# A change to a kernel

A Trainium2 kernel in Tile for eight cores. Each change is traced through the code before it is run; then its result is given, and at the end why.

## The inputs

From the reference program:

~~~python
kernel_name = 'mk_xattn_ffn_d1_seqx_r8_38d9ca'
~~~

The reference program's inputs, by name, type and shape, before any split over the cores:

~~~text
x: bfloat16 [8, 256, 256]
ctx_2048: bfloat16 [8, 1601, 256]
L0_xattn_W_fc: bfloat16 [256, 256]
L0_xattn_b_fc: bfloat16 [256]
L0_xattn_W_q: bfloat16 [256, 256]
L0_xattn_b_q: bfloat16 [256]
L0_xattn_W_k: bfloat16 [256, 256]
L0_xattn_b_k: bfloat16 [256]
L0_xattn_W_v: bfloat16 [256, 256, 1, 1]
L0_xattn_b_v: bfloat16 [256]
L0_ffn_gate_w: bfloat16 [256, 8]
L0_ffn_base_gate_up: bfloat16 [256, 1024]
L0_ffn_base_down: bfloat16 [512, 256]
L0_ffn_expert_gate_up: bfloat16 [8, 256, 1024]
L0_ffn_expert_down: bfloat16 [8, 512, 256]
~~~

## The kernel

This version passes the check below.

~~~python
import concourse.tile as tile
from concourse import bass, mybir
from concourse.masks import make_identity
F32 = mybir.dt.float32
BF = mybir.dt.bfloat16
FH = mybir.dt.float16
I32 = mybir.dt.int32
ACT = mybir.ActivationFunctionType
OP = mybir.AluOpType
AX = mybir.AxisListType
P = 128
NK = 1601
NT = 13
NP = NT * P
CH = [(0, 3), (3, 7), (7, 11), (11, 13)]
NSUB = 384
H = 16
DG = 16
E = 8
MARGIN = 65.0
CORES = ("core_a", "core_b", "hbm")
def input_shard_spec():
    return {"x": (CORES, None, None), "ctx_2048": (CORES, None, None)}
def ktile(j):
    return (j * P, min(P, NK - j * P))
class Kern:
    def __init__(self, tc, ins, outs):
        self.tc, self.nc, self.ins, self.out = tc, tc.nc, ins, outs[0]
    def load(self):
        nc, ins, sb = self.nc, self.ins, self.const
        x, ctx = ins["x"], ins["ctx_2048"]
        row = lambda n: ins[n][:].rearrange("(o f) -> o f", o=1)
        def rows(n, eng, part=1):
            t = sb.tile([part, 256], BF, name=n)
            eng.dma_start(out=t[:], in_=row(n) if part == 1 else row(n).broadcast_to([part, 256]))
            return t
        def w2(n, eng):
            w = sb.tile([P, 2, 256], BF, name=n)
            src = ins["L0_xattn_" + n]
            src = src[:, :, 0, 0] if n == "W_v" else src[:, :]
            eng.dma_start(out=w[:], in_=src.rearrange("(t p) f -> p t f", p=P))
            return w
        self.c, self.w = [], {}
        for a, (j0, j1) in enumerate(CH):
            self.c.append(sb.tile([P, j1 - j0, 256], BF, name=f"c{a}"))
        self.x = sb.tile([P, 2, 256], BF, name="x_sb")
        def cload(a):
            j0, j1 = CH[a]
            full = min(j1 * P, NK) // P - j0
            nc.sync.dma_start(out=self.c[a][:, 0:full, :], in_=ctx[0, j0 * P : (j0 + full) * P].rearrange("(j p) f -> p j f", p=P))
            if (j0 + full) < j1:
                nc.sync.dma_start(out=self.c[a][: NK - (j0 + full) * P, full, :], in_=ctx[0, (j0 + full) * P : NK])
        cload(0)
        self.w["W_fc"] = w2("W_fc", nc.scalar)
        nc.scalar.dma_start(out=self.x[:], in_=x[0].rearrange("(t p) f -> p t f", p=P))
        self.bfr = rows("L0_xattn_b_fc", nc.gpsimd)
        self.bkr = rows("L0_xattn_b_k", nc.gpsimd)
        self.bqr = rows("L0_xattn_b_q", nc.gpsimd)
        self.w["W_k"] = w2("W_k", nc.sync)
        self.w["W_q"] = w2("W_q", nc.scalar)
        cload(1)
        cload(2)
        cload(3)
        self.w["W_v"] = w2("W_v", nc.sync)
        self.bfb = sb.tile([P, 256], BF, name="bfb")
        nc.sync.dma_start(out=self.bfb[:], in_=row("L0_xattn_b_fc").broadcast_to([P, 256]))
        self.bvb = rows("L0_xattn_b_v", nc.sync, P)
        self.gw = sb.tile([64, 4, E], BF, name="gw")
        nc.sync.dma_start(out=self.gw[:], in_=ins["L0_ffn_gate_w"][:, :].rearrange("(c p) e -> p c e", p=64))
        self.wgu, self.wd = [], []
        for e in range(E + 1):
            gu = ins["L0_ffn_base_gate_up"][:, :] if e == 0 else ins["L0_ffn_expert_gate_up"][e - 1]
            dn = ins["L0_ffn_base_down"][:, :] if e == 0 else ins["L0_ffn_expert_down"][e - 1]
            a = sb.tile([P, 4, 512], BF, name=f"wgu{e}")
            for half in range(2):
                nc.sync.dma_start(out=a[64 * half : 64 * half + 64], in_=gu[:, 512 * half : 512 * half + 512].rearrange("(c p) f -> p c f", p=64))
            b = sb.tile([P, 4, 256], BF, name=f"wd{e}")
            nc.sync.dma_start(out=b[:], in_=dn.rearrange("(c p) f -> p c f", p=P))
            self.wgu.append(a)
            self.wd.append(b)
    def consts(self):
        nc, sb = self.nc, self.const
        self.idb = sb.tile([P, P], BF, name="idb")
        make_identity(nc, self.idb[:])
        self.idh = sb.tile([P, P], FH, name="idh")
        nc.gpsimd.tensor_copy(out=self.idh[:], in_=self.idb[:])
        self.one = sb.tile([1, 1], BF, name="one")
        nc.vector.memset(self.one[:], 1.0)
        self.wqT = sb.tile([P, 2, H, 32], BF, name="wqT")
        self.wkT = sb.tile([P, 2, H, 32], BF, name="wkT")
        nc.vector.memzero(self.wkT[:])
        nc.gpsimd.memzero(self.wqT[:])
        self.pm = sb.tile([P, 2], F32, name="pm")
        nc.vector.memset(self.pm[:], 0.0)
        for j in range(4):
            nc.vector.memset(self.pm[32 * j : 32 * j + 32, j % 2 : j % 2 + 1], 0.25)
        self.bpad = sb.tile([1, 2, H, 32], BF, name="bpad")
        nc.vector.memzero(self.bpad[:])
        nc.vector.memset(self.bpad[:, 0, :, 16:17], 1.0)
        self.Mp = sb.tile([P, 2, 4, 320], FH, name="Mp")
        nc.gpsimd.memzero(self.Mp[:])
        self.V = [sb.tile([P, H, 17], FH, name=f"V{j}") for j in range(NT)]
        nc.gpsimd.memset(self.V[NT - 1][:], 0.0)
        for j in range(NT):
            n = min(P, NK - j * P)
            nc.gpsimd.memset(self.V[j][:n, :, 16:17], 1.0)
        self.kT = [sb.tile([P, NP], FH, name=f"kT{g}") for g in range(4)]
        for g in range(4):
            nc.gpsimd.memset(self.kT[g][:, NK:NP], 0.0)
    def wtrans(self, n, dst, padded, eng):
        nc = self.nc
        ps = self.p1.tile([P, 2, 256], BF, name="p1")
        for ic in range(2):
            for oc in range(2):
                nc.tensor.transpose(ps[:, ic, oc * P : (oc + 1) * P], self.w[n][:, oc, ic * P : (ic + 1) * P], self.idb[:])
        if padded:
            o, i = dst[:].rearrange("p c h d -> p (c h) d")[:, :, 0:16], ps[:].rearrange("p c (h d) -> p (c h) d", d=16)
        else:
            o, i = dst[:], ps[:]
        if eng == "v":
            nc.vector.tensor_copy(out=o, in_=i)
        else:
            nc.scalar.copy(o, i)
    def biascols(self):
        nc, sb = self.nc, self.const
        for k, r in ((0, self.bkr), (1, self.bqr)):
            nc.gpsimd.tensor_copy(out=self.bpad[:, k, :, 0:16], in_=r[:].rearrange("p (h d) -> p h d", d=16))
        ps = self.p1.tile([P, 10], F32, name="p1")
        for oc in range(2):
            nc.tensor.matmul(ps[:, 8 + oc : 9 + oc], lhsT=self.bfr[:, oc * P : (oc + 1) * P], rhs=self.one[:], start=True, stop=True)
        for k in range(2):
            for g in range(4):
                nc.tensor.matmul(ps[:, k * 4 + g : k * 4 + g + 1], lhsT=self.bpad[:, k, g * 4 : g * 4 + 4, :].rearrange("p h d -> p (h d)"), rhs=self.one[:], start=True, stop=True)
        self.bc = sb.tile([P, 10], F32, name="bc")
        nc.vector.tensor_copy(out=self.bc[:], in_=ps[:])
    def rsqrt(self, v, nm):
        nc, sb = self.nc, self.small
        y = sb.tile([P, 1], F32, name=nm + "y")
        t = sb.tile([P, 1], F32, name=nm + "t")
        nc.vector.tensor_single_scalar(out=t[:].bitcast(I32), in_=v.bitcast(I32), scalar=1, op=OP.logical_shift_right)
        nc.vector.tensor_scalar(out=y[:].bitcast(I32), in0=t[:].bitcast(I32), scalar1=-1.0, scalar2=1597463007.0, op0=OP.mult, op1=OP.add)
        for _ in range(3):
            nc.vector.scalar_tensor_tensor(out=t[:], in0=y[:], scalar=v, in1=y[:], op0=OP.mult, op1=OP.mult)
            nc.vector.tensor_scalar(out=t[:], in0=t[:], scalar1=-0.5, scalar2=1.5, op0=OP.mult, op1=OP.add)
            nc.vector.tensor_mul(out=y[:], in0=y[:], in1=t[:])
        return y
    def stats(self, src, nm):
        nc, sb = self.nc, self.small
        mv = sb.tile([P, 2], F32, name=nm + "mv")
        st = sb.tile([P, 6], F32, name=nm + "st")
        nc.vector.bn_stats(out=st[:], in_=src)
        nc.vector.bn_aggr(out=mv[:], in_=st[:])
        nc.vector.tensor_scalar(out=mv[:, 1:2], in0=mv[:, 1:2], scalar1=1e-5, scalar2=None, op0=OP.add)
        return mv
    def query(self):
        nc, sb = self.nc, self.const
        r = sb.tile([P, 2, 256], FH, name="r")
        mvs = [self.stats(self.x[:, t, :], f"l1{t}") for t in range(2)]
        sd = self.small.tile([P, 2], F32, name="sd")
        for t in range(2):
            nc.scalar.activation(sd[:, t : t + 1], mvs[t][:, 1:2], ACT.Sqrt)
        nc.vector.reciprocal(out=sd[:], in_=sd[:])
        for t in range(2):
            nc.vector.tensor_scalar(out=r[:, t, :], in0=self.x[:, t, :], scalar1=mvs[t][:, 0:1], scalar2=sd[:, t : t + 1], op0=OP.subtract, op1=OP.mult)
        ps = self.p1.tile([P, 2, 256], FH, name="p1")
        for c in range(2):
            for t in range(2):
                nc.tensor.transpose(ps[:, c, t * P : (t + 1) * P], r[:, t, c * P : (c + 1) * P], self.idh[:])
        rT = sb.tile([P, 2, 256], FH, name="rT")
        nc.vector.tensor_copy(out=rT[:], in_=ps[:])
        refT = sb.tile([P, 2, 256], FH, name="refT")
        for oc in range(2):
            ps = self.p1.tile([P, 256], F32, name="p1")
            for ic in range(2):
                nc.tensor.matmul(ps[:], lhsT=self.wfT[:, ic, oc * P : (oc + 1) * P], rhs=rT[:, ic, :], start=ic == 0, stop=ic == 1)
            nc.scalar.activation(refT[:, oc, :], ps[:], ACT.Relu, bias=self.bc[:, 8 + oc : 9 + oc])
        self.q0 = []
        for g in range(4):
            ps = self.p1.tile([P, 256], F32, name="p1")
            for c in range(2):
                nc.tensor.matmul(ps[:], lhsT=self.wqT[:, c, g * 4 : g * 4 + 4, :].rearrange("p h d -> p (h d)"), rhs=refT[:, c, :], start=c == 0, stop=c == 1)
            q = sb.tile([P, 2, 2, P], FH, name=f"q0{g}")
            for b in range(2):
                nc.vector.tensor_scalar(out=q[:, :, b, :], in0=ps[:].rearrange("p (t q) -> p t q", t=2), scalar1=self.bc[:, 4 + g : 5 + g], scalar2=self.pm[:, b : b + 1], op0=OP.add, op1=OP.mult)
            self.q0.append(q)
        self.rT = rT
    def residual(self):
        nc, sb = self.nc, self.const
        self.xr = []
        for t in range(2):
            ps = self.p1.tile([P, 256], F32, name="p1")
            for c in range(2):
                nc.tensor.matmul(ps[:], lhsT=self.rT[:, c, t * P : (t + 1) * P], rhs=self.wfT[:, c, :], start=c == 0, stop=c == 1)
            xb = sb.tile([P, 256], F32, name=f"xb{t}")
            nc.gpsimd.tensor_add(out=xb[:], in0=self.x[:, t, :], in1=self.bvb[:])
            xr = sb.tile([P, 256], F32, name=f"xr{t}")
            nc.vector.tensor_add(out=xr[:], in0=ps[:], in1=self.bfb[:])
            nc.vector.scalar_tensor_tensor(out=xr[:], in0=xr[:], scalar=0.0, in1=xb[:], op0=OP.max, op1=OP.add)
            self.xr.append(xr)
    def keys(self, a):
        nc, sb = self.nc, self.const
        j0, j1 = CH[a]
        k0, n = j0 * P, min(j1 * P, NK) - j0 * P
        cT = sb.tile([P, 2, 512], BF, name=f"cT{a}")
        ps = self.aff.tile([P, 2, 1024], BF, name="aff")
        for c in range(2):
            for j in range(j1 - j0):
                w = min(P, n - j * P)
                nc.tensor.transpose(ps[:, c, j * P : j * P + w], self.c[a][:w, j, c * P : (c + 1) * P], self.idb[:w, :w])
            if a > 0 or c == 0:
                nc.vector.tensor_copy(out=cT[:, c, :n], in_=ps[:, c, :n])
            else:
                nc.scalar.copy(cT[:, c, :n], ps[:, c, :n])
        sT = sb.tile([P, 2, 512], FH, name=f"supT{a}")
        ps = self.aff.tile([P, 2, 512], F32, name="aff")
        for oc in range(2):
            for ic in range(2):
                nc.tensor.matmul(ps[:, oc, :n], lhsT=self.wfT[:, ic, oc * P : (oc + 1) * P], rhs=cT[:, ic, :n], start=ic == 0, stop=ic == 1)
            if oc == 0:
                nc.scalar.activation(sT[:, oc, :n], ps[:, oc, :n], ACT.Relu, bias=self.bc[:, 8 + oc : 9 + oc])
            else:
                nc.vector.tensor_scalar(out=sT[:, oc, :n], in0=ps[:, oc, :n], scalar1=self.bc[:, 8 + oc : 9 + oc], scalar2=0.0, op0=OP.add, op1=OP.max)
        self.supT.append(sT)
        for g in range(4):
            self.kgroup(a, g, g % 2 == 0 and a < 2)
    def kgroup(self, a, g, act):
        nc = self.nc
        j0, j1 = CH[a]
        k0, n = j0 * P, min(j1 * P, NK) - j0 * P
        ps = self.p1.tile([P, 512], F32, name="p1")
        for c in range(2):
            nc.tensor.matmul(ps[:, :n], lhsT=self.wkT[:, c, g * 4 : g * 4 + 4, :].rearrange("p h d -> p (h d)"), rhs=self.supT[a][:, c, :n], start=c == 0, stop=c == 1)
        if act:
            nc.scalar.activation(self.kT[g][:, k0 : k0 + n], ps[:, :n], ACT.Identity, bias=self.bc[:, g : g + 1])
        else:
            nc.vector.tensor_scalar(out=self.kT[g][:, k0 : k0 + n], in0=ps[:, :n], scalar1=self.bc[:, g : g + 1], scalar2=None, op0=OP.add)
    def values(self, a):
        nc = self.nc
        j0, j1 = CH[a]
        for j in range(j0, j1, 2):
            ps = self.p1.tile([P, 2, 256], F32, name="p1")
            for jj in range(j, min(j + 2, j1)):
                w = min(P, NK - jj * P)
                for c in range(2):
                    nc.tensor.matmul(ps[:w, jj - j, :], lhsT=self.supT[a][:, c, (jj - j0) * P : (jj - j0) * P + w], rhs=self.wvT[:, c, :], start=c == 0, stop=c == 1)
                nc.vector.tensor_copy(out=self.V[jj][:w, :, 0:16], in_=ps[:w, jj - j, :].rearrange("p (h d) -> p h d", d=16))
    def shift(self, t, g, nsub):
        nc = self.nc
        nm = self.small.tile([P, 2, 2], F32, name="nm", bufs=4)
        for b in range(2):
            pr = [self.p1.tile([P, 512], F32, name="p1") for r in range(2)]
            for r in range(2):
                s = slice(64 * r, 64 * r + 64)
                nc.tensor.matmul(pr[r][:, :nsub], lhsT=self.q0[g][s, t, b, :], rhs=self.kT[g][s, :nsub], start=True, stop=True)
            for r in range(2):
                nc.vector.tensor_reduce(out=nm[:, b, r : r + 1], in_=pr[r][:, :nsub], axis=AX.X, op=OP.max, negate=True)
        nc.vector.tensor_scalar(out=self.Mp[:, t, g, :].rearrange("p (b x) -> p b x", b=2)[:, :, 16:128:64], in0=nm[:], scalar1=-MARGIN, scalar2=None, op0=OP.add)
        ps = self.p1.tile([P, 2, P], FH, name="p1")
        for b in range(2):
            nc.tensor.transpose(ps[:, b, :], self.Mp[:, t, g, b * P : (b + 1) * P], self.idh[:])
        qb = self.const.tile([P, 2, P], FH, name=f"qb{t}{g}")
        nc.vector.tensor_add(out=qb[:], in0=ps[:], in1=self.q0[g][:, t, :, :])
        return qb
    def scores(self, t, g, qb):
        nc = self.nc
        pt = self.work.tile([P, NT, 4, P], BF, name="pt", bufs=3)
        for j0 in range(0, NT, 2):
            nj = min(2, NT - j0)
            ps = self.aff.tile([P, 2, 2, 256], F32, name="aff")
            for j in range(j0, j0 + nj):
                for r in range(2):
                    s = slice(64 * r, 64 * r + 64)
                    nc.tensor.matmul(ps[:, r, j - j0, :], lhsT=self.kT[g][s, j * P : (j + 1) * P], rhs=qb[s].rearrange("p b q -> p (b q)"), start=True, stop=True)
            nc.scalar.activation(pt[:, j0 : j0 + nj].rearrange("p k (r b) q -> p r k (b q)", r=2), ps[:, :, :nj, :], ACT.Exp)
        return pt
    def weigh(self, t, g, pt):
        nc = self.nc
        acc = [self.p1.tile([P, 4, 17], F32, name="p1") for r in range(2)]
        for j in range(NT):
            for h in range(4):
                for r in range(2):
                    s = slice(64 * r, 64 * r + 64)
                    nc.tensor.matmul(acc[r][:, h, :], lhsT=pt[s, j, h, :], rhs=self.V[j][s, g * 4 + h, :], start=(j == 0 and h == 0), stop=(j == NT - 1), skip_group_check=True)
        rec = self.small.tile([P, 4], F32, name="rec", bufs=4)
        at = self.small.tile([P, 4, 17], F32, name="at", bufs=2)
        nc.vector.tensor_copy(out=at[:], in_=acc[0][:])
        nc.vector.tensor_add(out=at[:], in0=at[:], in1=acc[1][:])
        nc.gpsimd.tensor_copy(out=self.S[:, t, g * 4 : g * 4 + 4], in_=at[:, :, 16])
        nc.vector.reciprocal(out=rec[:], in_=at[:, :, 16])
        nc.vector.tensor_mul(out=at[:, :, 0:16], in0=at[:, :, 0:16], in1=rec[:].unsqueeze(2).to_broadcast([P, 4, 16]))
        nc.vector.tensor_add(out=self.x1[t][:, g * 64 : (g + 1) * 64].rearrange("p (h d) -> p h d", d=16), in0=at[:, :, 0:16], in1=self.xr[t][:, g * 64 : (g + 1) * 64].rearrange("p (h d) -> p h d", d=16))
    def route(self, t):
        nc, sb = self.nc, self.small
        mv = self.stats(self.x1[t][:], f"l2{t}")
        y = self.rsqrt(mv[:, 1:2], f"r2{t}")
        h = self.work.tile([P, 4, 2, 64], FH, name="h", bufs=2)
        nc.vector.tensor_scalar(out=h[:], in0=self.x1[t][:].rearrange("p (c k) -> p c k", c=4).unsqueeze(2).to_broadcast([P, 4, 2, 64]), scalar1=mv[:, 0:1], scalar2=y[:, 0:1], op0=OP.subtract, op1=OP.mult)
        ps = self.p1.tile([P, 4, P], FH, name="p1")
        for c in range(4):
            nc.tensor.transpose(ps[:, c, :], h[:, c].rearrange("p a k -> p (a k)"), self.idh[:])
        hT = self.work.tile([P, 4, P], FH, name="hT", bufs=2)
        nc.vector.tensor_copy(out=hT[:], in_=ps[:])
        ps = self.p1.tile([P, E], F32, name="p1")
        for c in range(4):
            nc.tensor.matmul(ps[:], lhsT=hT[0:64, c, :], rhs=self.gw[:, c, :], start=c == 0, stop=c == 3)
        lg = sb.tile([P, E], F32, name=f"lg{t}")
        nc.vector.tensor_copy(out=lg[:], in_=ps[:])
        m8 = sb.tile([P, 8], F32, name=f"m8{t}")
        nc.vector.max(out=m8[:], in_=lg[:])
        nm = sb.tile([P, 1], F32, name=f"nm1{t}")
        nc.vector.tensor_scalar(out=nm[:], in0=m8[:, 0:1], scalar1=-1.0, scalar2=None, op0=OP.mult)
        ex = sb.tile([P, E], F32, name=f"ex{t}")
        nc.scalar.activation(ex[:], lg[:], ACT.Exp, bias=nm[:])
        cm = sb.tile([P, E], F32, name=f"cm{t}")
        sm = sb.tile([P, 1], F32, name=f"sm{t}")
        nc.vector.scalar_tensor_tensor(out=cm[:], in0=lg[:], scalar=m8[:, 1:2], in1=ex[:], op0=OP.is_ge, op1=OP.mult, accum_out=sm[:])
        nc.vector.reciprocal(out=sm[:], in_=sm[:])
        nc.vector.tensor_scalar(out=cm[:], in0=cm[:], scalar1=sm[:, 0:1], scalar2=0.5 if t == 0 else 1.0, op0=OP.mult, op1=OP.mult)
        return hT, cm
    def expert(self, t, e, hT, cm):
        nc = self.nc
        gp = [self.p1.tile([P, 4, P], F32, name="p1") for r in range(2)]
        for i in range(4):
            for c in range(4):
                for r in range(2):
                    s = slice(64 * r, 64 * r + 64)
                    nc.tensor.matmul(gp[r][:, i, :], lhsT=self.wgu[e][s, c, i * P : (i + 1) * P], rhs=hT[s, c, :], start=c == 0, stop=c == 3)
        ac = self.work.tile([P, 4, P], BF, name="ac", bufs=2)
        if t == 0:
            th = self.work.tile([P, 4, P], BF, name="th", bufs=2)
            nc.scalar.activation(th[:], gp[0][:], ACT.Tanh, scale=0.5)
            a = self.work.tile([P, 4, P], F32, name="a", bufs=2)
            nc.vector.scalar_tensor_tensor(out=a[:], in0=th[:], scalar=1.0, in1=gp[0][:], op0=OP.add, op1=OP.mult)
        else:
            a = self.work.tile([P, 4, P], F32, name="a", bufs=2)
            nc.scalar.activation(a[:], gp[0][:], ACT.Silu)
        nc.vector.tensor_mul(out=ac[:], in0=a[:], in1=gp[1][:])
        y = [self.p1.tile([P, 256], F32, name="p1") for r in range(2)]
        for i in range(4):
            for r in range(2):
                s = slice(64 * r, 64 * r + 64)
                nc.tensor.matmul(y[r][:], lhsT=ac[s, i, :], rhs=self.wd[e][s, i, :], start=i == 0, stop=i == 3)
        sc = (0.5 if t == 0 else 1.0) if e == 0 else cm[:, e - 1 : e]
        for r in range(2):
            out = self.o[:, t, :] if e == E and r == 1 else self.x1[t][:]
            nc.vector.scalar_tensor_tensor(out=out, in0=y[r][:], scalar=sc, in1=self.x1[t][:], op0=OP.mult, op1=OP.add)
    def run(self):
        tc, nc = self.tc, self.nc
        from contextlib import ExitStack
        with ExitStack() as es:
            self.const = es.enter_context(tc.sbuf_pool(name="const", bufs=1))
            self.work = es.enter_context(tc.sbuf_pool(name="work", bufs=2))
            self.small = es.enter_context(tc.sbuf_pool(name="small", bufs=2))
            self.aff = es.enter_context(tc.psum_pool(name="aff", bufs=2))
            self.p1 = es.enter_context(tc.psum_pool(name="p1", bufs=4))
            self.load()
            self.consts()
            sb = self.const
            self.wfT = sb.tile([P, 2, 256], BF, name="wfT")
            self.wvT = sb.tile([P, 2, 256], BF, name="wvT")
            self.S = sb.tile([P, 2, H], F32, name="S")
            self.x1 = [sb.tile([P, 256], F32, name=f"x1{t}") for t in range(2)]
            self.o = sb.tile([P, 2, 256], BF, name="o")
            self.supT = []
            self.wtrans("W_fc", self.wfT, False, "v")
            self.wtrans("W_k", self.wkT, True, "v")
            self.biascols()
            self.keys(0)
            self.wtrans("W_q", self.wqT, True, "s")
            self.query()
            steps = [(t, g) for t in range(2) for g in range(4)]
            qb = {(0, 0): self.shift(0, 0, NSUB)}
            for a in range(1, 4):
                self.keys(a)
            pts = {}
            pts[0, 0] = self.scores(0, 0, qb[0, 0])
            self.wtrans("W_v", self.wvT, False, "v")
            qb[0, 1] = self.shift(0, 1, NSUB)
            for a in range(4):
                self.values(a)
            self.residual()
            experts = []
            for i, (t, g) in enumerate(steps):
                if i + 1 < len(steps):
                    pts[steps[i + 1]] = self.scores(*steps[i + 1], qb[steps[i + 1]])
                    if i + 2 < len(steps):
                        qb[steps[i + 2]] = self.shift(*steps[i + 2], NSUB)
                self.weigh(t, g, pts[t, g])
                if g == 3:
                    hT, cm = self.route(t)
                    for e in range(E + 1):
                        self.expert(t, e, hT, cm)
            every = sb.tile([P, 8, 512], BF, name="every")
            with tc.collective(replica_groups=[list(range(8))], shared_outs=[every[:]], sems=1) as cc:
                (recv,) = cc.sems
                cc.remote_dma_broadcast_einops(every[:], self.o[:].rearrange("p t f -> p (t f)"), remote_sem=recv, repeat="R p f -> S p R f")
                cc.wait_inc(recv, 16, acquire=[every[:]])
            nc.sync.dma_start(out=self.out[:, :, :].rearrange("r (t p) f -> p r t f", p=P), in_=every[:].rearrange("p r (t f) -> p r t f", t=2))
def kernel(tc, ins, outs):
    Kern(tc, ins, outs).run()
~~~

## The check

Each version is built for the chip and then run in the instruction-level simulator with its race detector on. The run must end, and the outputs must be finite and agree with the reference within bounds. A version can fail by a data race, a semaphore race, a deadlock, NaN or inf, wrong values, a read of memory that it has not written, or a refusal by the build. The simulator fills memory that was never written with NaN and refuses most reads of bytes that still belong to an earlier tile. Tile gives a tile its slot at its first write; tiles of one tag take their slots in the order in which the code first writes them, while other ready work may be reordered; a deadlock over slots is found when the kernel is built. The race detector takes semaphore waits and drains, with what follows from them, as order. Queue order serves between TensorE's matmuls and transposes, except in the row-tile case below; on another engine it does not order a compute instruction's write after an earlier compute instruction's read, whatever the distance. It also counts as data races, when nothing orders them, two engines on one PSUM bank and 32-partition quadrant, reads included; two matmuls from different row tiles of one tiling mode into one bank and quadrant; and two Pool instructions in which different Q7 cores both read or both write the same 16 partitions, the cores being counted from each operand's start partition. A wait on an engine's compute instruction covers its earlier compute instructions. Most reads of SBUF or PSUM bytes last written under another tensor's name are refused, padding included.

## Change 1, to the kernel above

~~~diff
--- before.py
+++ after.py
@@ -26,6 +26,17 @@
 class Kern:
     def __init__(self, tc, ins, outs):
         self.tc, self.nc, self.ins, self.out = tc, tc.nc, ins, outs[0]
+    def bank(self, shape, dt):
+        n = self.turn[self.tick % len(self.turn)]
+        self.tick += 1
+        return self.ps[n].tile(shape, dt, name=n)
+    def warm(self, n):
+        nc = self.nc
+        z = self.const.tile([P, 512], BF, name="zeros")
+        nc.vector.memset(z[:], 0.0)
+        ps = self.bank([P, 512], F32)
+        for _ in range(n):
+            nc.tensor.matmul(ps[:], lhsT=z[:, 0:P], rhs=z[:], start=True, stop=True)
     def load(self):
         nc, ins, sb = self.nc, self.ins, self.const
         x, ctx = ins["x"], ins["ctx_2048"]
@@ -109,7 +120,7 @@
             nc.gpsimd.memset(self.kT[g][:, NK:NP], 0.0)
     def wtrans(self, n, dst, padded, eng):
         nc = self.nc
-        ps = self.p1.tile([P, 2, 256], BF, name="p1")
+        ps = self.bank([P, 2, 256], BF)
         for ic in range(2):
             for oc in range(2):
                 nc.tensor.transpose(ps[:, ic, oc * P : (oc + 1) * P], self.w[n][:, oc, ic * P : (ic + 1) * P], self.idb[:])
@@ -125,7 +136,7 @@
         nc, sb = self.nc, self.const
         for k, r in ((0, self.bkr), (1, self.bqr)):
             nc.gpsimd.tensor_copy(out=self.bpad[:, k, :, 0:16], in_=r[:].rearrange("p (h d) -> p h d", d=16))
-        ps = self.p1.tile([P, 10], F32, name="p1")
+        ps = self.bank([P, 10], F32)
         for oc in range(2):
             nc.tensor.matmul(ps[:, 8 + oc : 9 + oc], lhsT=self.bfr[:, oc * P : (oc + 1) * P], rhs=self.one[:], start=True, stop=True)
         for k in range(2):
@@ -162,7 +173,7 @@
         nc.vector.reciprocal(out=sd[:], in_=sd[:])
         for t in range(2):
             nc.vector.tensor_scalar(out=r[:, t, :], in0=self.x[:, t, :], scalar1=mvs[t][:, 0:1], scalar2=sd[:, t : t + 1], op0=OP.subtract, op1=OP.mult)
-        ps = self.p1.tile([P, 2, 256], FH, name="p1")
+        ps = self.bank([P, 2, 256], FH)
         for c in range(2):
             for t in range(2):
                 nc.tensor.transpose(ps[:, c, t * P : (t + 1) * P], r[:, t, c * P : (c + 1) * P], self.idh[:])
@@ -170,25 +181,28 @@
         nc.vector.tensor_copy(out=rT[:], in_=ps[:])
         refT = sb.tile([P, 2, 256], FH, name="refT")
         for oc in range(2):
-            ps = self.p1.tile([P, 256], F32, name="p1")
+            ps = self.bank([P, 256], F32)
             for ic in range(2):
                 nc.tensor.matmul(ps[:], lhsT=self.wfT[:, ic, oc * P : (oc + 1) * P], rhs=rT[:, ic, :], start=ic == 0, stop=ic == 1)
             nc.scalar.activation(refT[:, oc, :], ps[:], ACT.Relu, bias=self.bc[:, 8 + oc : 9 + oc])
-        self.q0 = []
-        for g in range(4):
-            ps = self.p1.tile([P, 256], F32, name="p1")
-            for c in range(2):
-                nc.tensor.matmul(ps[:], lhsT=self.wqT[:, c, g * 4 : g * 4 + 4, :].rearrange("p h d -> p (h d)"), rhs=refT[:, c, :], start=c == 0, stop=c == 1)
-            q = sb.tile([P, 2, 2, P], FH, name=f"q0{g}")
-            for b in range(2):
-                nc.vector.tensor_scalar(out=q[:, :, b, :], in0=ps[:].rearrange("p (t q) -> p t q", t=2), scalar1=self.bc[:, 4 + g : 5 + g], scalar2=self.pm[:, b : b + 1], op0=OP.add, op1=OP.mult)
-            self.q0.append(q)
-        self.rT = rT
+        self.rT, self.refT = rT, refT
+    def qgroup(self, g):
+        nc = self.nc
+        ps = self.bank([P, 256], F32)
+        for c in range(2):
+            nc.tensor.matmul(ps[:], lhsT=self.wqT[:, c, g * 4 : g * 4 + 4, :].rearrange("p h d -> p (h d)"), rhs=self.refT[:, c, :], start=c == 0, stop=c == 1)
+        qs = self.small.tile([P, 256], FH, name="qs")
+        nc.vector.tensor_scalar(out=qs[:], in0=ps[:], scalar1=self.bc[:, 4 + g : 5 + g], scalar2=None, op0=OP.add)
+        q = self.const.tile([P, 2, 2, P], FH, name=f"q0{g}")
+        for b in range(2):
+            eng = nc.vector if g == 0 else nc.gpsimd
+            eng.tensor_scalar(out=q[:, :, b, :], in0=qs[:].rearrange("p (t q) -> p t q", t=2), scalar1=self.pm[:, b : b + 1], scalar2=None, op0=OP.mult)
+        self.q0.append(q)
     def residual(self):
         nc, sb = self.nc, self.const
         self.xr = []
         for t in range(2):
-            ps = self.p1.tile([P, 256], F32, name="p1")
+            ps = self.bank([P, 256], F32)
             for c in range(2):
                 nc.tensor.matmul(ps[:], lhsT=self.rT[:, c, t * P : (t + 1) * P], rhs=self.wfT[:, c, :], start=c == 0, stop=c == 1)
             xb = sb.tile([P, 256], F32, name=f"xb{t}")
@@ -197,37 +211,30 @@
             nc.vector.tensor_add(out=xr[:], in0=ps[:], in1=self.bfb[:])
             nc.vector.scalar_tensor_tensor(out=xr[:], in0=xr[:], scalar=0.0, in1=xb[:], op0=OP.max, op1=OP.add)
             self.xr.append(xr)
-    def keys(self, a):
+    def sup(self, a):
         nc, sb = self.nc, self.const
         j0, j1 = CH[a]
-        k0, n = j0 * P, min(j1 * P, NK) - j0 * P
+        n = min(j1 * P, NK) - j0 * P
         cT = sb.tile([P, 2, 512], BF, name=f"cT{a}")
-        ps = self.aff.tile([P, 2, 1024], BF, name="aff")
-        for c in range(2):
-            for j in range(j1 - j0):
-                w = min(P, n - j * P)
+        ps = self.bank([P, 2, 512], BF)
+        for j in range(j1 - j0):
+            w = min(P, n - j * P)
+            for c in range(2):
                 nc.tensor.transpose(ps[:, c, j * P : j * P + w], self.c[a][:w, j, c * P : (c + 1) * P], self.idb[:w, :w])
-            if a > 0 or c == 0:
-                nc.vector.tensor_copy(out=cT[:, c, :n], in_=ps[:, c, :n])
-            else:
-                nc.scalar.copy(cT[:, c, :n], ps[:, c, :n])
+        nc.vector.tensor_copy(out=cT[:, :, :n], in_=ps[:, :, :n])
         sT = sb.tile([P, 2, 512], FH, name=f"supT{a}")
-        ps = self.aff.tile([P, 2, 512], F32, name="aff")
+        ps = self.ps["aff"].tile([P, 2, 512], F32, name="aff")
         for oc in range(2):
             for ic in range(2):
                 nc.tensor.matmul(ps[:, oc, :n], lhsT=self.wfT[:, ic, oc * P : (oc + 1) * P], rhs=cT[:, ic, :n], start=ic == 0, stop=ic == 1)
-            if oc == 0:
-                nc.scalar.activation(sT[:, oc, :n], ps[:, oc, :n], ACT.Relu, bias=self.bc[:, 8 + oc : 9 + oc])
-            else:
-                nc.vector.tensor_scalar(out=sT[:, oc, :n], in0=ps[:, oc, :n], scalar1=self.bc[:, 8 + oc : 9 + oc], scalar2=0.0, op0=OP.add, op1=OP.max)
+        nc.scalar.activation(sT[:, 0, :n], ps[:, 0, :n], ACT.Relu, bias=self.bc[:, 8:9])
+        nc.vector.tensor_scalar(out=sT[:, 1, :n], in0=ps[:, 1, :n], scalar1=self.bc[:, 9:10], scalar2=0.0, op0=OP.add, op1=OP.max)
         self.supT.append(sT)
-        for g in range(4):
-            self.kgroup(a, g, g % 2 == 0 and a < 2)
-    def kgroup(self, a, g, act):
+    def kgroup(self, a, g, act=False):
         nc = self.nc
         j0, j1 = CH[a]
         k0, n = j0 * P, min(j1 * P, NK) - j0 * P
-        ps = self.p1.tile([P, 512], F32, name="p1")
+        ps = self.bank([P, 512], F32)
         for c in range(2):
             nc.tensor.matmul(ps[:, :n], lhsT=self.wkT[:, c, g * 4 : g * 4 + 4, :].rearrange("p h d -> p (h d)"), rhs=self.supT[a][:, c, :n], start=c == 0, stop=c == 1)
         if act:
@@ -238,44 +245,48 @@
         nc = self.nc
         j0, j1 = CH[a]
         for j in range(j0, j1, 2):
-            ps = self.p1.tile([P, 2, 256], F32, name="p1")
-            for jj in range(j, min(j + 2, j1)):
+            ps = self.bank([P, 2, 256], F32)
+            js = range(j, min(j + 2, j1))
+            for jj in js:
                 w = min(P, NK - jj * P)
                 for c in range(2):
                     nc.tensor.matmul(ps[:w, jj - j, :], lhsT=self.supT[a][:, c, (jj - j0) * P : (jj - j0) * P + w], rhs=self.wvT[:, c, :], start=c == 0, stop=c == 1)
+            for jj in js:
+                w = min(P, NK - jj * P)
                 nc.vector.tensor_copy(out=self.V[jj][:w, :, 0:16], in_=ps[:w, jj - j, :].rearrange("p (h d) -> p h d", d=16))
     def shift(self, t, g, nsub):
         nc = self.nc
         nm = self.small.tile([P, 2, 2], F32, name="nm", bufs=4)
         for b in range(2):
-            pr = [self.p1.tile([P, 512], F32, name="p1") for r in range(2)]
+            pr = [self.bank([P, 512], F32) for r in range(2)]
             for r in range(2):
                 s = slice(64 * r, 64 * r + 64)
                 nc.tensor.matmul(pr[r][:, :nsub], lhsT=self.q0[g][s, t, b, :], rhs=self.kT[g][s, :nsub], start=True, stop=True)
             for r in range(2):
                 nc.vector.tensor_reduce(out=nm[:, b, r : r + 1], in_=pr[r][:, :nsub], axis=AX.X, op=OP.max, negate=True)
         nc.vector.tensor_scalar(out=self.Mp[:, t, g, :].rearrange("p (b x) -> p b x", b=2)[:, :, 16:128:64], in0=nm[:], scalar1=-MARGIN, scalar2=None, op0=OP.add)
-        ps = self.p1.tile([P, 2, P], FH, name="p1")
+        ps = self.bank([P, 2, P], FH)
         for b in range(2):
             nc.tensor.transpose(ps[:, b, :], self.Mp[:, t, g, b * P : (b + 1) * P], self.idh[:])
         qb = self.const.tile([P, 2, P], FH, name=f"qb{t}{g}")
         nc.vector.tensor_add(out=qb[:], in0=ps[:], in1=self.q0[g][:, t, :, :])
-        return qb
-    def scores(self, t, g, qb):
-        nc = self.nc
-        pt = self.work.tile([P, NT, 4, P], BF, name="pt", bufs=3)
-        for j0 in range(0, NT, 2):
-            nj = min(2, NT - j0)
-            ps = self.aff.tile([P, 2, 2, 256], F32, name="aff")
-            for j in range(j0, j0 + nj):
-                for r in range(2):
-                    s = slice(64 * r, 64 * r + 64)
-                    nc.tensor.matmul(ps[:, r, j - j0, :], lhsT=self.kT[g][s, j * P : (j + 1) * P], rhs=qb[s].rearrange("p b q -> p (b q)"), start=True, stop=True)
-            nc.scalar.activation(pt[:, j0 : j0 + nj].rearrange("p k (r b) q -> p r k (b q)", r=2), ps[:, :, :nj, :], ACT.Exp)
-        return pt
-    def weigh(self, t, g, pt):
-        nc = self.nc
-        acc = [self.p1.tile([P, 4, 17], F32, name="p1") for r in range(2)]
+        self.qb[t, g] = qb
+    def unit(self, t, g, j0):
+        nc = self.nc
+        if j0 == 0:
+            self.pt[t, g] = self.work.tile([P, NT, 4, P], BF, name="pt", bufs=3)
+        pt, qb = self.pt[t, g], self.qb[t, g]
+        nj = min(2, NT - j0)
+        ps = self.ps["aff"].tile([P, 2, 2, 256], F32, name="aff")
+        for j in range(j0, j0 + nj):
+            for r in range(2):
+                s = slice(64 * r, 64 * r + 64)
+                nc.tensor.matmul(ps[:, r, j - j0, :], lhsT=self.kT[g][s, j * P : (j + 1) * P], rhs=qb[s].rearrange("p b q -> p (b q)"), start=True, stop=True)
+        nc.scalar.activation(pt[:, j0 : j0 + nj].rearrange("p k (r b) q -> p r k (b q)", r=2), ps[:, :, :nj, :], ACT.Exp)
+    def weigh(self, t, g):
+        nc = self.nc
+        pt = self.pt[t, g]
+        acc = [self.ps[f"a{r}"].tile([P, 4, 17], F32, name=f"a{r}") for r in range(2)]
         for j in range(NT):
             for h in range(4):
                 for r in range(2):
@@ -289,20 +300,23 @@
         nc.vector.reciprocal(out=rec[:], in_=at[:, :, 16])
         nc.vector.tensor_mul(out=at[:, :, 0:16], in0=at[:, :, 0:16], in1=rec[:].unsqueeze(2).to_broadcast([P, 4, 16]))
         nc.vector.tensor_add(out=self.x1[t][:, g * 64 : (g + 1) * 64].rearrange("p (h d) -> p h d", d=16), in0=at[:, :, 0:16], in1=self.xr[t][:, g * 64 : (g + 1) * 64].rearrange("p (h d) -> p h d", d=16))
-    def route(self, t):
-        nc, sb = self.nc, self.small
+    def norm2(self, t):
+        nc = self.nc
         mv = self.stats(self.x1[t][:], f"l2{t}")
         y = self.rsqrt(mv[:, 1:2], f"r2{t}")
         h = self.work.tile([P, 4, 2, 64], FH, name="h", bufs=2)
         nc.vector.tensor_scalar(out=h[:], in0=self.x1[t][:].rearrange("p (c k) -> p c k", c=4).unsqueeze(2).to_broadcast([P, 4, 2, 64]), scalar1=mv[:, 0:1], scalar2=y[:, 0:1], op0=OP.subtract, op1=OP.mult)
-        ps = self.p1.tile([P, 4, P], FH, name="p1")
+        ps = self.ps["ga"].tile([P, 4, P], FH, name="ga")
         for c in range(4):
             nc.tensor.transpose(ps[:, c, :], h[:, c].rearrange("p a k -> p (a k)"), self.idh[:])
         hT = self.work.tile([P, 4, P], FH, name="hT", bufs=2)
         nc.vector.tensor_copy(out=hT[:], in_=ps[:])
-        ps = self.p1.tile([P, E], F32, name="p1")
+        self.hT[t] = hT
+    def route(self, t):
+        nc, sb = self.nc, self.small
+        ps = self.ps["a0"].tile([P, E], F32, name="a0")
         for c in range(4):
-            nc.tensor.matmul(ps[:], lhsT=hT[0:64, c, :], rhs=self.gw[:, c, :], start=c == 0, stop=c == 3)
+            nc.tensor.matmul(ps[:], lhsT=self.hT[t][0:64, c, :], rhs=self.gw[:, c, :], start=c == 0, stop=c == 3)
         lg = sb.tile([P, E], F32, name=f"lg{t}")
         nc.vector.tensor_copy(out=lg[:], in_=ps[:])
         m8 = sb.tile([P, 8], F32, name=f"m8{t}")
@@ -315,35 +329,53 @@
         sm = sb.tile([P, 1], F32, name=f"sm{t}")
         nc.vector.scalar_tensor_tensor(out=cm[:], in0=lg[:], scalar=m8[:, 1:2], in1=ex[:], op0=OP.is_ge, op1=OP.mult, accum_out=sm[:])
         nc.vector.reciprocal(out=sm[:], in_=sm[:])
-        nc.vector.tensor_scalar(out=cm[:], in0=cm[:], scalar1=sm[:, 0:1], scalar2=0.5 if t == 0 else 1.0, op0=OP.mult, op1=OP.mult)
-        return hT, cm
-    def expert(self, t, e, hT, cm):
-        nc = self.nc
-        gp = [self.p1.tile([P, 4, P], F32, name="p1") for r in range(2)]
+        nc.vector.tensor_scalar(out=cm[:], in0=cm[:], scalar1=sm[:, 0:1], scalar2=0.5, op0=OP.mult, op1=OP.mult)
+        self.cm[t] = cm
+    def gateup(self, t, e):
+        nc = self.nc
+        if t == 1 and e % 3 != 0:
+            pp = self.ps["aff"].tile([P, 2, 4, P], F32, name="aff")
+            gp, up = pp[:, 0], pp[:, 1]
+        else:
+            gp, up = self.ps["ga"].tile([P, 4, P], F32, name="ga")[:], self.ps["up"].tile([P, 4, P], F32, name="up")[:]
+        pr = (gp, up)
+        hT = self.hT[t]
         for i in range(4):
             for c in range(4):
                 for r in range(2):
                     s = slice(64 * r, 64 * r + 64)
-                    nc.tensor.matmul(gp[r][:, i, :], lhsT=self.wgu[e][s, c, i * P : (i + 1) * P], rhs=hT[s, c, :], start=c == 0, stop=c == 3)
-        ac = self.work.tile([P, 4, P], BF, name="ac", bufs=2)
+                    nc.tensor.matmul(pr[r][:, i, :], lhsT=self.wgu[e][s, c, i * P : (i + 1) * P], rhs=hT[s, c, :], start=c == 0, stop=c == 3)
+        th = self.work.tile([P, 4, P], FH, name="th", bufs=3)
+        us = self.work.tile([P, 4, P], BF, name="us", bufs=3)
+        a = self.work.tile([P, 4, P], BF, name="a", bufs=3)
+        ac = self.work.tile([P, 4, P], BF, name="ac", bufs=3)
+        nc.scalar.activation(th[:], gp, ACT.Tanh, scale=0.5)
         if t == 0:
-            th = self.work.tile([P, 4, P], BF, name="th", bufs=2)
-            nc.scalar.activation(th[:], gp[0][:], ACT.Tanh, scale=0.5)
-            a = self.work.tile([P, 4, P], F32, name="a", bufs=2)
-            nc.vector.scalar_tensor_tensor(out=a[:], in0=th[:], scalar=1.0, in1=gp[0][:], op0=OP.add, op1=OP.mult)
+            nc.vector.tensor_copy(out=us[:], in_=up)
         else:
-            a = self.work.tile([P, 4, P], F32, name="a", bufs=2)
-            nc.scalar.activation(a[:], gp[0][:], ACT.Silu)
-        nc.vector.tensor_mul(out=ac[:], in0=a[:], in1=gp[1][:])
-        y = [self.p1.tile([P, 256], F32, name="p1") for r in range(2)]
+            nc.scalar.copy(us[:], up)
+        nc.vector.scalar_tensor_tensor(out=a[:], in0=th[:], scalar=1.0, in1=gp, op0=OP.add, op1=OP.mult)
+        (nc.gpsimd if t == 0 else nc.vector).tensor_mul(out=ac[:], in0=a[:], in1=us[:])
+        self.ac[t, e] = ac
+    def down(self, t, e):
+        nc = self.nc
+        y = [self.ps[f"a{r}"].tile([P, 256], F32, name=f"a{r}") for r in range(2)]
         for i in range(4):
             for r in range(2):
                 s = slice(64 * r, 64 * r + 64)
-                nc.tensor.matmul(y[r][:], lhsT=ac[s, i, :], rhs=self.wd[e][s, i, :], start=i == 0, stop=i == 3)
-        sc = (0.5 if t == 0 else 1.0) if e == 0 else cm[:, e - 1 : e]
+                nc.tensor.matmul(y[r][:], lhsT=self.ac[t, e][s, i, :], rhs=self.wd[e][s, i, :], start=i == 0, stop=i == 3)
+        sc = 0.5 if e == 0 else self.cm[t][:, e - 1 : e]
         for r in range(2):
             out = self.o[:, t, :] if e == E and r == 1 else self.x1[t][:]
             nc.vector.scalar_tensor_tensor(out=out, in0=y[r][:], scalar=sc, in1=self.x1[t][:], op0=OP.mult, op1=OP.add)
+    def ffn(self, t):
+        yield lambda: self.norm2(t)
+        yield lambda: self.gateup(t, 0)
+        yield lambda: self.route(t)
+        for e in range(1, E + 1):
+            yield lambda e=e: self.gateup(t, e)
+            yield lambda e=e: self.down(t, e - 1)
+        yield lambda: self.down(t, E)
     def run(self):
         tc, nc = self.tc, self.nc
         from contextlib import ExitStack
@@ -351,8 +383,9 @@
             self.const = es.enter_context(tc.sbuf_pool(name="const", bufs=1))
             self.work = es.enter_context(tc.sbuf_pool(name="work", bufs=2))
             self.small = es.enter_context(tc.sbuf_pool(name="small", bufs=2))
-            self.aff = es.enter_context(tc.psum_pool(name="aff", bufs=2))
-            self.p1 = es.enter_context(tc.psum_pool(name="p1", bufs=4))
+            self.ps = {n: es.enter_context(tc.psum_pool(name=n, bufs=2 if n == "aff" else 1)) for n in ("aff", "ga", "up", "a0", "a1")}
+            self.turn, self.tick = ("ga", "up", "a0", "a1"), 0
+            self.warm(7)
             self.load()
             self.consts()
             sb = self.const
@@ -361,35 +394,64 @@
             self.S = sb.tile([P, 2, H], F32, name="S")
             self.x1 = [sb.tile([P, 256], F32, name=f"x1{t}") for t in range(2)]
             self.o = sb.tile([P, 2, 256], BF, name="o")
-            self.supT = []
+            self.supT, self.q0 = [], []
+            self.qb, self.pt, self.hT, self.cm, self.ac = {}, {}, {}, {}, {}
             self.wtrans("W_fc", self.wfT, False, "v")
             self.wtrans("W_k", self.wkT, True, "v")
             self.biascols()
-            self.keys(0)
+            self.sup(0)
+            self.kgroup(0, 0, True)
             self.wtrans("W_q", self.wqT, True, "s")
             self.query()
+            self.qgroup(0)
+            self.shift(0, 0, NSUB)
+            self.sup(1)
+            self.kgroup(1, 0, True)
+            for j in (0, 2, 4):
+                self.unit(0, 0, j)
+            for a in (2, 3):
+                self.sup(a)
+                self.kgroup(a, 0)
+            for j in (6, 8, 10, 12):
+                self.unit(0, 0, j)
+            self.kgroup(0, 1)
+            self.qgroup(1)
+            self.shift(0, 1, NSUB)
+            for a in (1, 2, 3):
+                self.kgroup(a, 1)
+            self.turn = ("ga", "up")
+            self.wtrans("W_v", self.wvT, False, "v")
+            self.residual()
             steps = [(t, g) for t in range(2) for g in range(4)]
-            qb = {(0, 0): self.shift(0, 0, NSUB)}
-            for a in range(1, 4):
-                self.keys(a)
-            pts = {}
-            pts[0, 0] = self.scores(0, 0, qb[0, 0])
-            self.wtrans("W_v", self.wvT, False, "v")
-            qb[0, 1] = self.shift(0, 1, NSUB)
-            for a in range(4):
-                self.values(a)
-            self.residual()
-            experts = []
-            for i, (t, g) in enumerate(steps):
-                if i + 1 < len(steps):
-                    pts[steps[i + 1]] = self.scores(*steps[i + 1], qb[steps[i + 1]])
-                    if i + 2 < len(steps):
-                        qb[steps[i + 2]] = self.shift(*steps[i + 2], NSUB)
-                self.weigh(t, g, pts[t, g])
-                if g == 3:
-                    hT, cm = self.route(t)
-                    for e in range(E + 1):
-                        self.expert(t, e, hT, cm)
+            side = {i: [] for i in range(9)}
+            side[1] += [lambda a=a: self.values(a) for a in range(4)]
+            side[1] += [lambda a=a: self.kgroup(a, 2) for a in range(1)] + [lambda: self.qgroup(2), lambda: self.shift(0, 2, NSUB)] + [lambda a=a: self.kgroup(a, 2) for a in range(1, 4)]
+            side[2] += [lambda a=a: self.kgroup(a, 3) for a in range(1)] + [lambda: self.qgroup(3), lambda: self.shift(0, 3, NSUB)] + [lambda a=a: self.kgroup(a, 3) for a in range(1, 4)]
+            side[2] += [lambda: self.shift(1, 0, NSUB), lambda: self.shift(1, 1, NSUB)]
+            side[3] += [lambda: self.shift(1, 2, NSUB), lambda: self.shift(1, 3, NSUB)]
+            f0 = list(self.ffn(0))
+            for i in range(1, 9):
+                if i == 4:
+                    side[4] = f0[:3]
+                if i > 4:
+                    side[i] = f0[3 + (i - 5) * 6 : 3 + (i - 4) * 6]
+                if i == 8:
+                    side[8] = f0[21:]
+                todo = list(side[i])
+                slots = list(range(0, NT, 2)) if i < 8 else [None]
+                for k, j in enumerate(slots):
+                    if j is not None:
+                        self.unit(*steps[i], j)
+                    if k == min(1, len(slots) - 1):
+                        self.weigh(*steps[i - 1])
+                    if i == 4 and k <= 1:
+                        continue
+                    n = -(-len(todo) // (len(slots) - k))
+                    for f in todo[:n]:
+                        f()
+                    todo = todo[n:]
+            for f in self.ffn(1):
+                f()
             every = sb.tile([P, 8, 512], BF, name="every")
             with tc.collective(replica_groups=[list(range(8))], shared_outs=[every[:]], sems=1) as cc:
                 (recv,) = cc.sems
~~~

### Trace

1. The diff in order.
 - `bank` rotates over `self.turn`; `warm` adds a `zeros` tile (1024 B) and 7 matmuls into `ga`.
 - `wtrans`, `biascols`, `query`, `residual`, `shift`, `kgroup` and `values` take PSUM from `bank`.
 - `qgroup` splits the query and adds `qs`; groups 1 to 3 scale on GpSimd.
 - `sup` replaces `keys`, with a [P,2,512] BF bank.
 - `unit` replaces `scores`, one j pair per call; `weigh` uses `a0` and `a1`.
 - `norm2` uses `ga`; `route` uses `a0`.
 - `gateup` uses `ga`/`up` or `aff`, with `th`, `us`, `a`, `ac` at bufs=3; `down` uses `a0`/`a1`; `ffn` yields closures.
 - `run` opens five PSUM pools, interleaves the work and spreads `side[i]` over slots.

2. PSUM space. `aff` holds 2 × 4096 B, which is four banks. `ga`, `up`, `a0` and `a1` hold one each. The total is 8 × 2 KiB, which the Trainium skill's PSUM page gives per partition. The largest `bank` shape, [P,512] F32 or [P,2,512] BF, is exactly 2048 B.

3. SBUF space, in bytes per partition.
 - const: loads 14400 (c 6656, x 1024, W 4096, rows and broadcasts 2560, gw 64); wgu 36864, wd 18432; identities 512; one and pm 64; wqT/wkT 4096; bpad 2048; Mp 5120; V 7072; kT 13312; bc 64; r/rT/refT 3072; q0 4096; xb/xr 4096; cT 8192; supT 8192; qb 4096; wfT/wvT 2048; S 128; x1 2048; o 1024; every 8192; zeros 1024. Sum 148192.
 - work: pt 39936, h and hT 4096, four tags × 3 × 1024 = 12288. Sum 56320.
 - small: about 3456, `qs` being 1024 of it.
 - Total 207968, against about 208 KiB. It fits by about 4,800 bytes.

4. `warm`: who writes `z` before the matmuls? `nc.vector.memset(z[:], 0.0)` covers it all. The bank is never read, and every matmul has start=True. Nothing depends on the result.

5. `sup(3)`: n = 1601 − 1408 = 193, with widths 128 and 65. The transposes cover columns 0 to 192 for both c, and the copy reads `ps[:, :, :n]`. The odd width pairs its last element with column 193, which nobody reads. For a=0, three tiles of 128 cover n = 384.

6. `qgroup`: is GpSimd given PSUM? No: it reads `qs` and `pm`, both SBUF, and `qs` comes from a VectorE read of PSUM. The scale is 0.25 or 0, so only the fp16 rounding moves. All Pool operands start at partition 0, so each core stays on its own partitions.

7. Early units: `unit(0,0,j)` for j = 0, 2, 4 reads key tiles 0 to 5. Chunks 0 and 1 hold tiles 0 to 6, and `kgroup(0,0,True)` and `kgroup(1,0,True)` precede. Units 6 to 12 follow chunks 2 and 3, and columns 1601 to 1663 come from the memset. `shift(0,0,384)` needs chunk 0 alone.

8. Slots of the single-buffer tags: could a holder wait on a later holder? `shift` writes both `pr`, reduces both, then takes the next bank. `gateup` drains `ga` and `up` itself, and `down` and `weigh` drain `a0` and `a1` themselves. `ac` for e lives until `down(e)`, one gateup later, with three slots. No cycle shows. In each pair, row tiles r=0 and r=1 write different banks, in `aff` too, since the index r steps 2 KiB.

9. Main loop, i = 1. `side[1]` has 4 `values`, then `kgroup(0,2)`, `qgroup(2)`, `shift(0,2)` and three `kgroup`s: 10 entries. `slots` is 0, 2, ..., 12, seven entries.
 - k=0: `unit(0,1,0)`. The test `k == min(1, len(slots) - 1)` is 0 == 1, false. `n = -(-len(todo) // (len(slots) - k))` = ceil(10/7) = 2, so `values(0)` and `values(1)` run.
 - k=1: `unit(0,1,2)`, then `self.weigh(*steps[i - 1])`, which is `weigh(0,0)`. Only afterwards is n = ceil(8/6) = 2, and `values(2)` and `values(3)` run.
 Does `weigh` need the later values? It runs `for j in range(NT)` and reads `self.V[j][s, g * 4 + h, :]` for j = 0 to 12.

10. What V holds at that point. `values(0)` filled V[0] to V[2] and `values(1)` filled V[3] to V[6]. V[7] to V[10] belong to chunk 2, V[11] and V[12] to chunk 3. Earlier writers in `consts`: `nc.gpsimd.memset(self.V[NT - 1][:], 0.0)` zeroes V[12] alone, and the loop of memsets sets only column 16:17 of each. So columns 0:16 of V[7] to V[11] have no writer before `weigh(0,0)` in the code. No call to `values` precedes the loop; the old version ran all four before any `weigh`.

11. Can scheduling rescue it? Tile derives dependencies from traced order, so the later `values(2)` becomes a write after that read and must wait for it. The reading matmul therefore always sees the unwritten columns. V is in a bufs=1 pool with one name per j, so the bytes carry no earlier tile and hold the NaN fill. Each V[7] has its slot already from the memset, so the build finds no missing tile. The products for j = 7 put NaN in columns 0:16 of both accumulators, and `at`, `x1[0]` and the output follow.

12. Later trips, briefly. i=2 finds `kT[2]` and `qb[0,2]` finished, as the last k runs all of todo. i=4 skips side work for k ≤ 1, so `norm2(0)` follows `weigh(0,3)`. `f0` has 22 entries, sliced 3, then 6, 6, 6, then 1, so none is lost. With `scale=0.5` tanh and the factor 0.5, SiLU holds for both t.

13. Weighing. The banks, slots, space and engine operands close. The one finding is certain on every schedule: `weigh(0,0)` is traced before `values(2)` and `values(3)`. It is an unwritten read whose visible form is the NaN fill passing through a matmul. As V[7] is partly written, NaN on the way is the likelier report, with an explicit unwritten-read refusal second. The forecast is failure by NaN.

Verdict before the run: it produces NaN or inf (chance of passing: 4 in 100).

### Result

The version read memory that it had not written, or went out of bounds.

~~~text
concourse.bass_interp.WorkerFailure: Worker process crashed during simulation: 1 (exit code 1), 2 (exit code 1), 3 (exit code 1), 4 (exit code 1), 5 (exit code 1), 6 (exit code 1), 7 (exit code 1), 8 (exit code 1)
Worker 1 raised RuntimeError: Attempt to read data for sbuf tensor V7_235 (id: 55) accessed memory that's partially uninitialized
(The other workers' errors are in this exception's `raised`, and on stderr.)
~~~

## Trying a fix

Steps 9 and 10 found this fault. The message's `V7_235` is `self.V[7]`: its column 16 was memset, hence "partially uninitialized", while `values(2)` was traced after `weigh(0,0)`. The refusal replaces the forecast NaN. A repair must trace all four `values` calls first.

~~~diff
--- before.py
+++ after.py
@@ -443,5 +443,5 @@
                     if j is not None:
                         self.unit(*steps[i], j)
-                    if k == min(1, len(slots) - 1):
+                    if k == min(2 if i == 1 else 1, len(slots) - 1):
                         self.weigh(*steps[i - 1])
                     if i == 4 and k <= 1:
~~~

With i=1, k=0 and k=1 each run two `values` entries, so `weigh(0,0)` at k=2 finds V[0] to V[12] written. Other trips keep their place, including the single slot of i=8. No tile or byte is added; `pt` still has three slots. The remaining risk is a race or a wrong value that the early crash hid, since nothing after it has been checked. Chance of passing: 88 in 100.

The patched version passed the check.

The pass confirms that tracing `weigh(0,0)` after `values(2)` and `values(3)` clears the refusal and that no second fault shows; the patched version was not run on a chip. The patch cures the fault: every V tile is now written before it is read. It gives up one slot, as `weigh(0,0)` now follows `unit(0,1,4)`. Running all four `values` in slot 0 would be another place to mend.

## Why change 1 failed

The rule, from the message and the check: most reads that cover unwritten bytes are refused, this matmul's among them. In the original kernel all four `values(a)` calls stood before the loop over `steps`, so every V was full before any `weigh`.

On a chip. The result would be wrong too (not run): by the code, the later `values` calls cannot supply the attention sum, which would use whatever SBUF held.

The trace in hindsight. The forecast named the right cause and the wrong form: it expected NaN, but the simulator refused the read. Steps 9 and 10 decided it, with the trip count and V's writers.

Step 11, "put NaN in columns 0:16 of both accumulators, and `at`, `x1[0]` and the output follow", is false for this run, which stopped at the read of V7. Step 13, "whose visible form is the NaN fill passing through a matmul" and "NaN on the way is the likelier report", is false for the same reason; the refusal it ranked second occurred, and the check lists a read of unwritten memory as a failure of its own.

Step 12, "`f0` has 22 entries, sliced 3, then 6, 6, 6, then 1", is false: 3 + 16 + 1 = 20 entries, sliced 3, 6, 6, 5, 0. Its conclusion that none is lost stands.

The patched version's pass supports the closed doubts on space, banks and slots, in the simulator only.

To carry over. When producers are moved into a side queue interleaved with their consumer, count how many entries have been traced when the consumer is traced, and compare with the whole range it reads. Most reads that cover the unwritten part of a partly written tile, such as this matmul's read of `V[7]`, are refused before any NaN spreads.
